# A change to a kernel

A Trainium2 kernel in raw Bass. Each change is traced through the code before it is run; then its result is given, and at the end why.

## The inputs

From the reference program:

~~~python
kernel_name = 'mk_adaln_d1_jaxref_r8_5e7944'
~~~

The reference program's inputs, by name, type and shape:

~~~text
L0_attn_x: float32 [16, 512, 128]
L0_attn_w_qkv: float32 [3072, 128]
L0_attn_w_out: float32 [128, 1024]
L0_ffn_Wqkv: float32 [384, 128]
L0_ffn_bqkv: float32 [384]
L0_ffn_Wo: float32 [128, 128]
L0_ffn_bo: float32 [128]
L0_ffn_g1: float32 [128]
L0_ffn_be1: float32 [128]
L0_ffn_g2: float32 [128]
L0_ffn_be2: float32 [128]
L0_ffn_Wg: float32 [8, 128]
L0_ffn_W1: float32 [8, 128, 512]
L0_ffn_b1: float32 [8, 512]
L0_ffn_W2: float32 [8, 512, 128]
L0_ffn_b2: float32 [8, 128]
L0_c: float32 [16, 128]
L0_wmod: float32 [128, 768]
~~~

## The kernel

This version passes the check below. Parts that the changes do not touch are left out, as marked.

~~~python
from contextlib import ExitStack
import concourse.bass as bass
from concourse import mybir
F32 = mybir.dt.float32
F32R = mybir.dt.float32r
BF = mybir.dt.bfloat16
I32 = mybir.dt.int32
U32 = mybir.dt.uint32
ALU = mybir.AluOpType
ACT = mybir.ActivationFunctionType
AX = mybir.AxisListType
P = 128
NB, T, C = 16, 512, 128
NH, G = 16, 8
NI = NB * G
NT = NB * T // P
NE, DF = 8, 512
NS = NT + NE
RW = 3 * C + 1
IX, XC, GC = C, C + 1, 2 * C + 1
STR = NB * T + P
OOB = 1 << 20
EPS = 1e-5
WK, NW = 96, T // 64
def program(nc, a, out, debug=None):
    x_d = a["x"].rearrange("(n p) c -> p n c", p=P)
    x1_d = nc.dram_tensor("x1_scratch", [T, NB, C], F32).ap()
    md_d = nc.dram_tensor("mod_scratch", [2, NB, 3 * C], F32).ap()
    xs_d = nc.dram_tensor("sorted_scratch", [NE * STR + NE * P, RW], F32).ap()
    top = ExitStack()
    with top:
        def sbt(ctx, name, shape, dt=F32):
            return ctx.enter_context(nc.sbuf_tensor(name, shape, dt))
        def sem(name):
            return top.enter_context(nc.semaphore(name))
        banks = [top.enter_context(nc.psum_tensor(f"bank{i}", [P, 512], F32)) for i in range(8)]
        ident = sbt(top, "ident", [P, P])
        identb = sbt(top, "identb", [P, P], BF)
        b1t = sbt(top, "b1t", [P, NE * 4])
        modp = sbt(top, "modp", [P, 3 * C])
        bc = sbt(top, "bc", [P, 6, C])
        wfa = sbt(top, "wfa", [P, 4 * C + NE + 3])
        con = sbt(top, "con", [P, 8 * NE + NS])
        rows = sbt(top, "rows", [P, NT], I32)
        trf = sbt(top, "trf", [P, 2 * P])
        bkf = sbt(top, "bkf", [P, P])
        s_l2 = sem("s_l2")
# ... lines 48 to 62 left out
        mv = sbt(p1, "mv", [P, 4, 2])
# ... lines 64 to 118 left out
        s_ln = sem("a_ln")
# ... lines 120 to 137 left out
        s_ve = sem("a_ve")
# ... lines 139 to 149 left out
        PJ, SC, TR, OB, ACC = banks[0:2], banks[2:4], banks[4:6], banks[6], banks[7]
        LS, LE, LT, LV, LO, LY = 2, 3, 4, 5, 6, 9
        SLOTS = NI + LY
# ... lines 153 to 163 left out
        def vd_count(n):
            return (32 if n % 4 == 3 else 48) * (n // 4 + 1)
# ... lines 166 to 168 left out
                def x_in(b):
                    sp.dma_start(xt[b % 4][:, :, :], x_d[:, 4 * b:4 * b + 4, :]).then_inc(s_x[b % 4], 16)
# ... lines 171 to 254 left out
                def to_columns(b):
                    dst = bank_of(("xn", b))
                    pe.wait_ge(s_xn, b + 1)
                    for j in range(4):
                        ins = pe.transpose(dst[:, j * P:(j + 1) * P], xn[:, j, :], ident[:, :])
                    ins.then_inc(s_pj, 1)
                def spread(b, dst):
                    pe.matmul(dst[:, 0:384], ident[0:NB, b:b + 1].to_broadcast([NB, P]), ms[:, 0, :], start=True, stop=True)\
                        .then_inc(s_mb, 1)
                def values(n):
                    b, h, j = n // 8, n // 4 % 2, n % 4
                    o = 2048 + 512 * h
                    dst = bank_of(("v", n))
                    x0, x1_ = (t[b % 2][:, j * P:(j + 1) * P] for t in (xh, xl))
                    if n % 8 == 0:
                        pe.wait_ge(s_wlo, 3)
                        pe.wait_ge(s_xl, b + 1)
                    pe.matmul(dst[:, :], x0, wh[:, o:o + 512], start=True, stop=False)
                    pe.matmul(dst[:, :], x0, wl[:, o:o + 512], start=False, stop=False)
                    pe.matmul(dst[:, :], x1_, wh[:, o:o + 512], start=False, stop=True).then_inc(s_pj, 1)
# ... lines 275 to 369 left out
                def link(ins):
                    n[0] += 1
                    ins.then_inc(s_dv, 1)
                    dve.wait_ge(s_dv, n[0])
                def layer_stats(b):
                    x = xt[b % 4]
                    dve.wait_ge(s_x[b % 4], 16 * (b // 4 + 1))
                    for j in range(4):
                        dve.bn_stats(st[:, j, :], x[:, j, :]).then_inc(s_st, 1)
                    dve.wait_ge(s_st, 8 * b + 4)
                    if b:
                        dve.wait_ge(s_hc, b)
                    for j in range(4):
                        dve.bn_aggr(mv[:, j, :], st[:, j, :]).then_inc(s_st, 1)
                def centre(b):
                    dve.wait_ge(s_ln, 2 * b + 2)
                    if b:
                        dve.wait_ge(s_xn, b)
                    for j in range(4):
                        ins = dve.tensor_scalar(hh[:, j, :], xt[b % 4][:, j, :], mv[:, j, 0:1], lnr[:, j:j + 1],
                                                ALU.subtract, ALU.mult)
                    ins.then_inc(s_hc, 1)
                def x_low(b):
                    dve.wait_ge(s_xh, b + 1)
                    dve.tensor_tensor(xl[b % 2][:, :], PJ[pj_use[("xn", b)] % 2][:, :], xh[b % 2][:, :].bitcast(F32),
                                      ALU.subtract).then_inc(s_xl, 1)
# ... lines 396 to 530 left out
                def scale(b):
                    pool.wait_ge(s_sq, 4 * b + 4)
                    if b:
                        pool.wait_ge(s_xn, b)
                    pool.tensor_scalar(rms[:, :], ssq[:, :], 1.0 / C, 1e-6, ALU.mult, ALU.add).then_inc(s_rm, 1)
                    pool.wait_ge(s_rm, 2 * b + 1)
                    pool.tensor_tensor(rms[:, :], rms[:, :], nhalf[:, :], ALU.pow).then_inc(s_rm, 1)
# ... lines 538 to 581 left out
                def squares(b):
                    act.wait_ge(s_hm, 2 * b + 2)
                    if b:
                        act.wait_ge(s_rm, 2 * b - 1)
                    for j in range(4):
                        if b or j:
                            act.wait_ge(s_sq, 4 * b + j)
                        act.activation(sq[:, :], hh[:, j, :], ACT.Square, accum_out=ssq[:, j:j + 1]).then_inc(s_sq, 1)
                def scaled(b):
                    act.wait_ge(s_rm, 2 * b + 2)
                    if b:
                        act.wait_ge(s_pj, pj_use[("xn", b - 1)] + 1)
                    for j in range(4):
                        ins = act.activation(xn[:, j, :], hh[:, j, :], ACT.Copy, scale=rms[:, j:j + 1])
                    ins.then_inc(s_xn, 1)
                def x_high(b):
                    u = pj_use[("xn", b)]
                    act.wait_ge(s_pj, u + 1)
                    if b >= 2:
                        act.wait_ge(s_pj, pj_use[("rope", 8 * (b - 2) + 7, 1)] + 1)
                    act.activation(xh[b % 2][:, :], PJ[u % 2][:, :], ACT.Copy).then_inc(s_xh, 1)
                def mod_out(b):
                    act.wait_ge(s_mb, b + 1)
                    act.activation(mod[:, b, :], banks[4 + b][:, 0:384], ACT.Copy).then_inc(s_mev, 1)
# ... lines 606 to 663 left out
        if debug == 1:
            return
        phase2(nc, a, out, top, sbt, sem, banks, x1_d, xs_d,
               (ident, identb, b1t, modp, bc, wfa, con, rows, trf, bkf, s_l2), debug)
def phase2(nc, a, out, top, sbt, sem, banks, x1_d, xs_d, keep, debug):
    ident, identb, b1t, modp, bc, wfa, con, rows, trf, bkf, s_l2 = keep
    NQ = NT // 4
    NR = 11
    rr = sbt(top, "rr", [P, 4 * NR, RW])
    w8 = con[:, 0:4 * NE].rearrange("p (j e) -> p j e", e=NE)
    ebase = con[:, 4 * NE:8 * NE].rearrange("p (j e) -> p j e", e=NE)
    steps = con[:, 8 * NE:]
# ... lines 676 to 678 left out
    gcol = sbt(top, "gcol", [P, 3])
    s_sca = [sem(f"s_sca{n}") for n in range(4)]
    p2 = ExitStack()
    wf, wfo, wg, fb = wfa[:, 0:3 * C], wfa[:, 3 * C:4 * C], wfa[:, 4 * C:4 * C + NE], wfa[:, 4 * C + NE:]
    gg = sbt(p2, "gg", [P, 2, C])
    blk_m = sbt(p2, "blkm", [P, 4, 32], BF)
    trb = sbt(p2, "trb", [P, 2 * P], BF)
    nhalf = sbt(p2, "fnh", [P, 8])
    hc = [sbt(p2, f"hc{n}", [P, 4, C]) for n in range(2)]
    h2 = [sbt(p2, f"h2{n}", [P, 4, C]) for n in range(7)]
    hT = [sbt(p2, f"hT{n}", [P, 4 * P]) for n in range(2)]
    qT = [sbt(p2, f"fq{n}", [P, 4 * P]) for n in range(2)]
    kT = [sbt(p2, f"fk{n}", [P, 4 * P]) for n in range(2)]
    va = [sbt(p2, f"fv{n}", [P, 4, C]) for n in range(3)]
# ... lines 693 to 696 left out
    ri = [sbt(p2, f"fri{n}", [P, 16]) for n in range(2)]
    pT = [sbt(p2, f"fpt{n}", [P, 4 * P]) for n in range(2)]
    oT = [sbt(p2, f"foT{n}", [P, 4 * P]) for n in range(2)]
    uu = [sbt(p2, f"uu{n}", [P, 4, C]) for n in range(2)]
    yT = sbt(p2, "yT", [P, 4 * P])
    lg = sbt(p2, "lg", [P, 4, NE])
    oh = [sbt(p2, f"oh{n}", [P, 4, NE], BF) for n in range(2)]
    sel = sbt(p2, "sel", [P, 4, NE])
    rk = sbt(p2, "rk", [P, 4, NE])
    top1 = sbt(p2, "top1", [P, 4])
    st = [sbt(p2, f"fst{n}", [P, 4, 6]) for n in range(2)]
    mv = [sbt(p2, f"fmv{n}", [P, 2, 4, 2]) for n in range(2)]
    rs = [sbt(p2, f"frs{n}", [P, 2, 4]) for n in range(2)]
# ... lines 710 to 714 left out
    s_ws = [sem("s_ws0"), sem("s_ws1")]
# ... lines 716 to 718 left out
    s_do = sem("s_do")
    s_eo = sem("s_eo")
    s_ao = sem("s_ao")
    s_b1 = sem("s_bn1")
    s_b2 = sem("s_bn2")
    s_ln = sem("s_ln")
    s_cn = sem("s_cn")
    s_cy = sem("s_cy")
    s_h2 = sem("s_h2")
    s_fl = [sem("s_fl0"), sem("s_fl1")]
    s_r = sem("s_r")
    s_he = sem("s_he")
    s_qe = sem("s_qe")
    s_ke = sem("s_ke")
    s_ve = sem("s_ve")
# ... lines 734 to 740 left out
    s_pe = sem("s_pe")
    s_pv = sem("s_fpv")
    s_oe = sem("s_oe")
    s_u = sem("s_u")
    s_ye = sem("s_ye")
    s_le = sem("s_le")
    s_pk = sem("s_pk")
    s_oh = sem("s_oh")
    s_rkd = sem("s_rkd")
    s_pl = sem("s_pl")
    s_sl = sem("s_sl")
    X, RING = banks[0:4], banks[4:8]
    FIRST, LAST = -3, NQ + 6
    order = []
    for s in range(FIRST, LAST):
        order += [w for w in (("t1", s), ("q", s), ("k", s), ("rk", s - 6), ("pt", s - 2), ("v", s), ("t3", s - 5),
                              ("lg", s - 5), ("wo", s - 3)) if 0 <= w[1] < NQ]
    r_use = {w: n for n, w in enumerate(order)}
    emptied = {"t1": s_he, "q": s_qe, "k": s_ke, "pt": s_pe, "v": s_ve, "t3": s_ye, "lg": s_le, "wo": s_u, "rk": s_rkd}
    def ring(*w):
        return RING[r_use[w] % 4]
    def quad(v):
        return 0 <= v < NQ
    def norms(s):
        return 4 * len([v for v in range(FIRST, s + 1) if quad(v + 2) or quad(v - 4)])
    w1s = [sbt(p2, f"w1s{n}", [P, DF]) for n in range(2)]
# ... lines 767 to 771 left out
    s_bx = sem("s_bx")
# ... lines 773 to 776 left out
    NG = 8
# ... lines 778 to 788 left out
    NX, NF = NR, 4
    xs = [rr[:, 4 * n:4 * n + 4, :] for n in range(NX)]
    yh = [sbt(p2, f"yh{n}", [P, 2 * P], BF) for n in range(2)]
    yl = [sbt(p2, f"yl{n}", [P, 2 * P], BF) for n in range(2)]
    hx, ux, zx, ox = va, h2[0:2], h2[2:4], h2[4:7]
    xst = [sbt(p2, f"xst{n}", [P, 4, 6]) for n in range(2)]
    xmv = [sbt(p2, f"xmv{n}", [P, 4, 2]) for n in range(2)]
    xrs = [sbt(p2, f"xrs{n}", [P, 4]) for n in range(2)]
# ... lines 797 to 816 left out
    TY, HB, MB = banks[0:2], banks[2:4], banks[4:8]
    NQX = NS // 4
    def expert_words(eng):
        return nc.values_load_multi_w_load_instructions(pki[0:1, :], [eng], min_val=0, max_val=NE ** NG - 1)[1]
    def expert(words, t):
        return (words[t // NG] >> (3 * (t % NG))) & (NE - 1)
    def quad_rows(u):
        k = 4 * (u % NR)
        return rr[:, k:k + 4, :]
    with nc.Block() as blk:
        @blk.sync
        def _(sp):
            for u in range(NQ):
                if u >= 3:
                    sp.wait_ge(s_b1, 8 * (u - 2))
                if u >= NR:
                    sp.wait_ge(s_sca[(u - NR) % 4], 64 * ((u - NR) // 4 + 1))
                    sp.wait_ge(s_cn, u - NR + 1)
                src = x1_d[32 * u:32 * u + 32].rearrange("(k t) b c -> (t b) k c", k=4)
                sp.dma_start(quad_rows(u)[:, :, XC:XC + C], src).then_inc(s_xq[u % 3], 16)
                if 3 <= u < NR + 3:
                    sp.wait_ge(s_po, 5)
                    sp.dma_start(quad_rows(u - 3)[:, :, GC:GC + C], gg[:, 0:1, :].to_broadcast([P, 4, C])).then_inc(s_fl[(u - 3) % 2], 16)
                if u == 3:
                    for e in range(2):
                        sp.dma_start(w1s[e][:, :], a["W1"][:, e * DF:(e + 1) * DF]).then_inc(s_ws[e], 16)
                if u == 6:
                    sp.dma_start(w2[:, :, :, :], a["W2"]).then_inc(s_l3, 16)
                    sp.dma_start(b2r[:, :], a["b2"]).then_inc(s_l3, 16)
            sp.wait_ge(s_pz, 2)
            sp.wait_ge(s_pad, 1)
            for e in range(NE // 2):
                row = sp.value_load(padi[0:1, e:e + 1], min_val=0, max_val=NE * STR - P)
                sp.dma_start(xs_d[bass.ds(row, P), :], pad[:, :]).then_inc(s_pd, 16)
            sp.wait_ge(s_pd, 16 * NE)
            for n in range(4):
                sp.wait_ge(s_sca[n], 16 * NT // 4)
            sp.wait_ge(s_te, 1)
            for q in range(NQX):
                if q >= NX:
                    sp.wait_ge(s_fin[(q - NX) % NF], 64 * ((q - NX) // NF + 1))
                for k in range(4):
                    row = sp.value_load(offi[0:1, 4 * q + k:4 * q + k + 1], min_val=0, max_val=NE * (STR + P) - P)
                    sp.dma_start(xs[q % NX][:, k, :], xs_d[bass.ds(row, P), :]).then_inc(s_xs[q % NX], 16)
        @blk.gpsimd
        def _(pool):
# ... lines 863 to 876 left out
            for s in range(FIRST, LAST):
                if quad(s + 2) or quad(s - 4):
# ... lines 879 to 884 left out
                        pool.wait_ge(s_cn, s + 1)
                    if quad(s - 6):
                        pool.wait_ge(s_cy, s - 5)
                    pool.tensor_scalar(r, m[:, :, :, 1], EPS, None, ALU.add).then_inc(s_ln, 1)
                    pool.tensor_scalar(z, m[:, :, :, 0], -1.0, None, ALU.mult).then_inc(s_ln, 1)
                    pool.wait_ge(s_ln, n + 2)
                    pool.tensor_tensor(r, r, nhalf[:, :].rearrange("p (a b) -> p a b", a=2), ALU.pow).then_inc(s_ln, 1)
                    pool.wait_ge(s_ln, n + 3)
                    pool.tensor_tensor(z, z, r, ALU.mult).then_inc(s_ln, 1)
# ... lines 894 to 902 left out
                    t = pp[u % 2][:, :, :].rearrange("p h (j k) -> p (h j) k", j=4)
                    pool.tensor_tensor(t, t, ri[u % 2][:, :].unsqueeze(2).to_broadcast([P, 16, 32]), ALU.mult)\
                        .then_inc(s_nm, 1)
                u = s - 6
                if quad(u):
                    pool.wait_ge(s_sl, u + 1)
                    pool.wait_ge(s_cy, u + 1)
                    pool.wait_ge(s_ix, u + 1)
                    pool.wait_ge(s_c0, u + 1)
# ... lines 912 to 918 left out
            def residual(q):
                pool.wait_ge(s_xs[q % NX], 64 * (q // NX + 1))
                if q >= 2:
                    pool.wait_ge(s_ux, q - 1)
                pool.tensor_tensor(yg[q % 2][:, :, :], xs[q % NX][:, :, 0:C], bc[:, 0:1, :].to_broadcast([P, 4, C]),
                                   ALU.mult).then_inc(s_yg, 1)
# ... lines 925 to 945 left out
        @blk.tensor
        def _(pe):
            def bank(*w):
                n = r_use[w]
                if n >= 4:
                    kind, v = order[n - 4]
                    pe.wait_ge(emptied[kind], v + 1)
                return RING[n % 4]
            pe.wait_ge(s_l2, 16 * 6)
            pe.transpose(X[0][:, 0:P], bc[:, 0, :], ident[:, :])
            pe.transpose(X[0][:, P:2 * P], bc[:, 1, :], ident[:, :])
            pe.transpose(X[0][:, 2 * P:3 * P], bc[:, 4, :], ident[:, :]).then_inc(s_eo, 1)
            pe.wait_ge(s_do, 7)
            pe.wait_ge(s_ao, 1)
            for s in range(FIRST, LAST):
                u = s
                if quad(u):
                    pe.wait_ge(s_h2, 2 * u + 2)
                    dst = bank("t1", u)
                    for j in range(4):
                        ins = pe.transpose(dst[:, j * P:(j + 1) * P], h2[u % 7][:, j, :], ident[:, :])
                    ins.then_inc(s_r, 1)
                u = s - 1
                if quad(u):
                    pe.wait_ge(s_qe, u + 1)
                    pe.wait_ge(s_ke, u + 1)
                    if u >= 2:
                        pe.wait_ge(s_oe, 4 * (u - 1))
                    for h in range(4):
                        pe.matmul(X[h][:, 0:P], identb[:, :], blk_m[:, :, :], start=True, stop=False, skip_group_check=True)
# ... lines 976 to 984 left out
                if quad(u):
                    pe.wait_ge(s_he, u + 1)
                    for kind, o in (("q", 0), ("k", C)):
                        pe.matmul(bank(kind, u)[:, :], wf[:, o:o + C], hT[u % 2][:, :], start=True, stop=True).then_inc(s_r, 1)
                u = s - 6
                if quad(u):
                    pe.wait_ge(s_oh, u + 1)
                    dst = bank("rk", u)
# ... lines 993 to 999 left out
                if quad(u):
                    pe.wait_ge(s_nm, u + 1)
                    dst = bank("pt", u)
                    for h in range(4):
                        ins = pe.transpose(dst[:, h * P:(h + 1) * P], pp[u % 2][:, h, :], ident[:, :])
                    ins.then_inc(s_r, 1)
                u = s
                if quad(u):
                    dst = bank("v", u)
                    for g in range(4):
                        ins = pe.matmul(dst[:, g * C:(g + 1) * C], hT[u % 2][:, g * P:(g + 1) * P], wf[:, 2 * C:],
                                        start=True, stop=True)
                    ins.then_inc(s_r, 1)
                u = s - 5
                if quad(u):
                    pe.wait_ge(s_cy, u + 1)
                    dst = bank("t3", u)
                    for j in range(4):
                        ins = pe.transpose(dst[:, j * P:(j + 1) * P], quad_rows(u)[:, j, 0:C], ident[:, :])
                    ins.then_inc(s_r, 1)
                u = s - 2
                if quad(u):
# ... lines 1022 to 1031 left out
                                                pT[u % 2][r, h * P + 32 * g:h * P + 32 * g + 32],
                                                start=True, stop=True, skip_group_check=True)
                    ins.then_inc(s_pv, 1)
                u = s - 5
                if quad(u):
                    pe.wait_ge(s_ye, u + 1)
                    dst = bank("lg", u)
                    for j in range(4):
                        ins = pe.matmul(dst[:, j * NE:(j + 1) * NE], yT[:, j * P:(j + 1) * P], wg, start=True, stop=True)
                    if u < NE:
                        pe.wait_ge(s_ws[u % 2], 16 * (u // 2 + 1))
                        for c in range(4):
                            ins = pe.matmul(dst[:, 4 * NE + c:4 * NE + c + 1], w1s[u % 2][:, c * P:(c + 1) * P],
                                            gcol[:, 1:2], start=True, stop=True)
                    ins.then_inc(s_r, 1)
                u = s - 3
                if quad(u):
                    pe.wait_ge(s_oe, 4 * u + 4)
                    dst = bank("wo", u)
                    for j in range(4):
                        ins = pe.matmul(dst[:, j * C:(j + 1) * C], oT[u % 2][:, j * P:(j + 1) * P], wfo,
                                        start=True, stop=True)
                    ins.then_inc(s_r, 1)
            pe.wait_ge(s_te, 1)
            def turn(r):
                q, k = divmod(r, 2)
                pe.wait_ge(s_xs[q % NX], 64 * (q // NX + 1))
                if r >= 2:
                    pe.wait_ge(s_yl, r - 1)
                for h in range(2):
                    ins = pe.transpose(TY[r % 2][:, h * P:(h + 1) * P], xs[q % NX][:, 2 * k + h, 0:C], ident[:, :])
                ins.then_inc(s_ty, 1)
            def up(t, e):
                r, h = divmod(t, 2)
                pe.wait_ge(s_yl, r + 1)
                if t >= 2:
                    pe.wait_ge(s_hx, t - 1)
                y0, y1 = (y[r % 2][:, h * P:(h + 1) * P] for y in (yh, yl))
                for c in range(4):
                    o = HB[t % 2][:, c * P:(c + 1) * P]
                    pe.matmul(o, w1h[:, bass.ds(e * DF + c * P, P)], y0, start=True, stop=False)
                    pe.matmul(o, w1h[:, bass.ds(e * DF + c * P, P)], y1, start=False, stop=False)
                    ins = pe.matmul(o, w1l[:, bass.ds(e * DF + c * P, P)], y0, start=False, stop=True)
                ins.then_inc(s_hm, 1)
            def down(t, e):
                q, k = divmod(t, 4)
                pe.wait_ge(s_hx, t + 1)
                if t >= 4:
                    pe.wait_ge(s_b2b, t - 3)
                for c in range(4):
                    ins = pe.matmul(MB[k][:, 0:C], hx[t % 3][:, c, :],
                                    w2f[:, bass.ds(e * DF + c * C, C)], start=(c == 0), stop=(c == 3))
                ins.then_inc(s_m2, 1)
# ... lines 1085 to 1097 left out
        def _(act):
            act.wait_ge(s_eo, 1)
            act.activation(gcol[:, 0:1], X[0][:, 0:1], ACT.Copy)
            act.activation(gcol[:, 1:2], X[0][:, P:P + 1], ACT.Copy)
            act.activation(gcol[:, 2:3], X[0][:, 2 * P:2 * P + 1], ACT.Copy, scale=-1.0).then_inc(s_ao, 1)
            for s in range(FIRST, LAST):
                e = s - 4
                if 2 <= e < NE:
                    act.wait_ge(s_wlo, e - 1)
                    act.wait_ge(s_bx, e - 1)
                    act.dma_start(w1s[e % 2][:, :], a["W1"][:, e * DF:(e + 1) * DF]).then_inc(s_ws[e % 2], 16)
                u = s
                if quad(u):
                    act.wait_ge(s_r, r_use[("t1", u)] + 1)
                    if u == 0:
                        act.wait_ge(s_ao, 1)
                    if u >= 2:
                        act.wait_ge(s_r, r_use[("v", u - 2)] + 1)
                    act.activation(hT[u % 2][:, :].rearrange("c (g j k) -> c j g k", g=4, j=4),
                                   ring("t1", u)[:, :].rearrange("c (j g k) -> c j g k", g=4, j=4), ACT.Identity,
                                   bias=gcol[:, 2:3]).then_inc(s_he, 1)
                u = s - 5
                if quad(u):
                    act.wait_ge(s_ln, norms(s - 1))
                    for j in range(4):
                        ins = act.activation(quad_rows(u)[:, j, 0:C], uu[u % 2][:, j, :], ACT.Identity,
                                             scale=rs[(s - 1) % 2][:, 1, j:j + 1], bias=nb[(s - 1) % 2][:, 1, j:j + 1])
                    ins.then_inc(s_cy, 1)
                u = s
                if quad(u):
                    act.wait_ge(s_r, r_use[("q", u)] + 1)
                    if u >= 2:
                        act.wait_ge(s_sc, u - 1)
                    act.activation(qT[u % 2][:, :], ring("q", u)[:, :], ACT.Identity, bias=fb[:, 0:1]).then_inc(s_qe, 1)
                u = s - 1
                if quad(u):
                    act.wait_ge(s_dd, 4 * u + 4)
# ... lines 1135 to 1137 left out
                u = s
                if quad(u):
                    act.wait_ge(s_r, r_use[("k", u)] + 1)
                    act.activation(kT[u % 2][:, :], ring("k", u)[:, :], ACT.Identity, bias=fb[:, 1:2]).then_inc(s_ke, 1)
                u = s - 2
                if quad(u):
                    act.wait_ge(s_r, r_use[("pt", u)] + 1)
                    if u >= 2:
                        act.wait_ge(s_pv, u - 1)
                    act.activation(pT[u % 2][:, :], ring("pt", u)[:, :], ACT.Copy).then_inc(s_pe, 1)
                u = s
                if quad(u):
                    act.wait_ge(s_r, r_use[("v", u)] + 1)
                    if u >= 3:
                        act.wait_ge(s_pv, u - 2)
                    act.activation(va[u % 3][:, :, :], ring("v", u)[:, :].rearrange("p (g c) -> p g c", g=4), ACT.Copy)\
                        .then_inc(s_ve, 1)
                u = s - 5
                if quad(u):
                    act.wait_ge(s_r, r_use[("t3", u)] + 1)
                    if u >= 1:
                        act.wait_ge(s_r, r_use[("lg", u - 1)] + 1)
                    act.activation(yT[:, :], ring("t3", u)[:, :], ACT.Identity, scale=gcol[:, 0:1], bias=gcol[:, 1:2])\
                        .then_inc(s_ye, 1)
                u = s + 2
                if quad(u):
                    act.wait_ge(s_ln, norms(s))
                    if u >= 2:
                        act.wait_ge(s_h2, 2 * u - 3)
# ... lines 1167 to 1171 left out
                if quad(u):
                    act.wait_ge(s_pv, u + 1)
                    if u >= 2:
                        act.wait_ge(s_r, r_use[("wo", u - 2)] + 1)
                    for j in range(4):
                        act.activation(oT[u % 2][:, j * P:(j + 1) * P], X[j][:, 0:P], ACT.Identity, bias=fb[:, 2:3])\
                            .then_inc(s_oe, 1)
                e = s - 5
                if 0 <= e < NE:
# ... lines 1181 to 1191 left out
            def high(r):
                act.wait_ge(s_ty, r + 1)
                if r >= 2:
                    act.wait_ge(s_hm, 2 * (r - 1))
                act.activation(yh[r % 2][:, :], TY[r % 2][:, 0:2 * P], ACT.Copy).then_inc(s_yh, 1)
# ... lines 1197 to 1211 left out
        def _(dve):
            def stats(src, k, u, m, done):
                if u:
                    dve.wait_ge(done, 8 * u)
                for j in range(4):
                    dve.bn_stats(st[k][:, j, :], src[:, j, :]).then_inc(done, 1)
                dve.wait_ge(done, 8 * u + 4)
                for j in range(4):
                    dve.bn_aggr(m[:, k, j, :], st[k][:, j, :]).then_inc(done, 1)
            def prepare():
                dve.wait_ge(s_l2, 16 * 6)
                dve.tensor_tensor(modp[:, 0:C], modp[:, 0:C], bc[:, 4, :], ALU.add).then_inc(s_do, 1)
                for g in range(4):
                    r = slice(32 * g, 32 * g + 32)
                    dve.tensor_copy(blk_m[r, :, :], bkf[r, r].unsqueeze(1).to_broadcast([32, 4, 32])).then_inc(s_do, 1)
                dve.tensor_copy(trb[:, :], trf[:, :]).then_inc(s_do, 1)
                dve.tensor_copy(carry[:, :], ebase[:, 0, :]).then_inc(s_do, 1)
            dve.wait_ge(s_po, 3)
            for s in range(FIRST, LAST):
                if s == FIRST + 1:
                    prepare()
                u = s - 4
                if quad(u):
                    dve.wait_ge(s_r, r_use[("wo", u)] + 1)
                    dve.wait_ge(s_h2, 2 * u + 2)
                    if u >= 2:
                        dve.wait_ge(s_cy, u - 1)
                    dve.tensor_tensor(uu[u % 2][:, :, :], ring("wo", u)[:, :].rearrange("p (j c) -> p j c", j=4),
                                      h2[u % 7][:, :, :], ALU.add).then_inc(s_u, 1)
                    dve.wait_ge(s_u, u + 1)
                    if u >= 2:
                        dve.wait_ge(s_ln, norms(s - 2))
                    stats(uu[u % 2], 1, u, mv[s % 2], s_b2)
                u = s - 1
                if quad(u):
                    dve.wait_ge(s_sc, u + 1)
# ... lines 1248 to 1257 left out
                                          ALU.subtract).then_inc(s_dd, 1)
                u = s + 1
                if quad(u):
                    v = h2[u % 7][:, :, :]
                    dve.wait_ge(s_cn, u + 1)
                    if u >= 7:
                        dve.wait_ge(s_u, u - 6)
# ... lines 1265 to 1276 left out
                    if u >= 2:
                        dve.wait_ge(s_nm, u - 1)
                    dve.reciprocal(ri[u % 2][:, :], sums[:, :]).then_inc(s_ri, 1)
                u = s - 6
                if quad(u):
                    k = ring("rk", u)[:, 0:5 * NE].rearrange("p (j e) -> p j e", e=NE)
                    dve.wait_ge(s_r, r_use[("rk", u)] + 1)
# ... lines 1284 to 1296 left out
                if quad(u):
                    dve.wait_ge(s_xq[u % 3], 16 * (u // 3 + 1))
                    if u >= 2:
                        dve.wait_ge(s_ln, norms(s - 1))
                    stats(quad_rows(u)[:, :, XC:XC + C], 0, u, mv[(s + 1) % 2], s_b1)
                u = s - 5
                if quad(u):
                    dve.wait_ge(s_r, r_use[("lg", u)] + 1)
                    if u >= 1:
                        dve.wait_ge(s_oh, u)
                    if u < NE:
                        dve.tensor_tensor(b1t[:, 4 * u:4 * u + 4], b1t[:, 4 * u:4 * u + 4],
                                          ring("lg", u)[:, 4 * NE:4 * NE + 4], ALU.add).then_inc(s_bx, 1)
                    dve.tensor_copy(lg[:, :, :], ring("lg", u)[:, 0:4 * NE].rearrange("p (j e) -> p j e", j=4))\
                        .then_inc(s_le, 1)
                    dve.wait_ge(s_le, u + 1)
                    dve.tensor_reduce(top1[:, :], lg[:, :, :], AX.X, ALU.max).then_inc(s_pk, 1)
                    dve.wait_ge(s_pk, 4 * u + 1)
                    dve.tensor_tensor(sel[:, :, :], lg[:, :, :], top1[:, :].unsqueeze(2).to_broadcast([P, 4, NE]),
# ... lines 1316 to 1336 left out
            def link(ins):
                n[0] += 1
                ins.then_inc(s_rt, 1)
                dve.wait_ge(s_rt, n[0])
# ... lines 1341 to 1365 left out
            def low(r):
                dve.wait_ge(s_yh, r + 1)
                if r >= 2:
                    dve.wait_ge(s_hm, 2 * (r - 1))
                dve.tensor_tensor(yl[r % 2][:, :], TY[r % 2][:, 0:2 * P], yh[r % 2][:, :], ALU.subtract)\
                    .then_inc(s_yl, 1)
# ... lines 1372 to 1420 left out
def _tables():
# ... lines 1422 to 1436 left out
    blk = np.tile(blk, (1, 4)).astype(np.float32)
    tri = (np.arange(P)[:, None] < np.arange(P)[None, :]).astype(np.float32)
    con = np.concatenate([np.tile(8.0 - np.arange(NE, dtype=np.float32), (P, 4)),
                          np.tile(float(STR) * np.arange(NE, dtype=np.float32), (P, 4)),
                          128.0 * np.arange(NS)[None, :] + np.arange(P)[:, None]], 1)
    p, n = np.arange(P)[:, None], np.arange(NT)[None, :]
    rows = ((p % NB) * T + 8 * n + p // NB).astype(np.int32)
# ... lines 1444 to 1463 left out
def kernel(**inputs):
# ... lines 1465 to 1471 left out
    args = {k: nc.dram_tensor(f"in_{k}", v.shape, _mybir.dt.from_np(v.dtype), kind="ExternalInput").ap()
            for k, v in data.items()}
    out = nc.dram_tensor("out_0", (NB * T, C), _mybir.dt.float32, kind="ExternalOutput").ap()
# ... lines 1475 to 1478 left out
~~~

## The check

Each version is built for the chip and then run in the instruction-level simulator with its race detector on. The run must end, and the outputs must be finite and agree with the reference within bounds. A version can fail by a data race, a semaphore race, a deadlock, NaN or inf, wrong values, a read of memory that it has not written, or a refusal by the build. The simulator fills memory that was never written with NaN and refuses most reads of bytes that still belong to an earlier tile. The race detector takes semaphore waits and drains, with what follows from them, as order. Queue order serves between TensorE's matmuls and transposes, except in the row-tile case below; on another engine it does not order a compute instruction's write after an earlier compute instruction's read, whatever the distance. It also counts as data races, when nothing orders them, two engines on one PSUM bank and 32-partition quadrant, reads included; two matmuls from different row tiles of one tiling mode into one bank and quadrant; and two Pool instructions in which different Q7 cores both read or both write the same 16 partitions, the cores being counted from each operand's start partition. A wait on an engine's compute instruction covers its earlier compute instructions. Most reads of SBUF or PSUM bytes last written under another tensor's name are refused, padding included.

## Change 1, to the kernel above

~~~diff
--- before.py
+++ after.py
@@ -33,7 +33,9 @@
             return ctx.enter_context(nc.sbuf_tensor(name, shape, dt))
         def sem(name):
             return top.enter_context(nc.semaphore(name))
-        banks = [top.enter_context(nc.psum_tensor(f"bank{i}", [P, 512], F32)) for i in range(8)]
+        banks = [top.enter_context(nc.psum_tensor(f"bank{i}", [P, 512], F32)) for i in range(4)]
+        wide = [top.enter_context(nc.psum_tensor(f"bank{4 + 2 * i}", [P, 1024], F32)) for i in range(2)]
+        banks += [wide[i // 2][:, 512 * (i % 2):512 * (i % 2) + 512] for i in range(4)]
         ident = sbt(top, "ident", [P, P])
         identb = sbt(top, "identb", [P, P], BF)
         b1t = sbt(top, "b1t", [P, NE * 4])
@@ -664,11 +666,12 @@
         if debug == 1:
             return
         phase2(nc, a, out, top, sbt, sem, banks, x1_d, xs_d,
-               (ident, identb, b1t, modp, bc, wfa, con, rows, trf, bkf, s_l2), debug)
+               (ident, identb, b1t, modp, bc, wfa, con, rows, trf, bkf, s_l2, wide), debug)
 def phase2(nc, a, out, top, sbt, sem, banks, x1_d, xs_d, keep, debug):
-    ident, identb, b1t, modp, bc, wfa, con, rows, trf, bkf, s_l2 = keep
+    ident, identb, b1t, modp, bc, wfa, con, rows, trf, bkf, s_l2, wide = keep
     NQ = NT // 4
     NR = 11
+    CE = C + NE
     rr = sbt(top, "rr", [P, 4 * NR, RW])
     w8 = con[:, 0:4 * NE].rearrange("p (j e) -> p j e", e=NE)
     ebase = con[:, 4 * NE:8 * NE].rearrange("p (j e) -> p j e", e=NE)
@@ -685,7 +688,7 @@
     trb = sbt(p2, "trb", [P, 2 * P], BF)
     nhalf = sbt(p2, "fnh", [P, 8])
     hc = [sbt(p2, f"hc{n}", [P, 4, C]) for n in range(2)]
-    h2 = [sbt(p2, f"h2{n}", [P, 4, C]) for n in range(7)]
+    h2 = [sbt(p2, f"h2{n}", [P, 4, CE]) for n in range(7)]
     hT = [sbt(p2, f"hT{n}", [P, 4 * P]) for n in range(2)]
     qT = [sbt(p2, f"fq{n}", [P, 4 * P]) for n in range(2)]
     kT = [sbt(p2, f"fk{n}", [P, 4 * P]) for n in range(2)]
@@ -697,8 +700,13 @@
     ri = [sbt(p2, f"fri{n}", [P, 16]) for n in range(2)]
     pT = [sbt(p2, f"fpt{n}", [P, 4 * P]) for n in range(2)]
     oT = [sbt(p2, f"foT{n}", [P, 4 * P]) for n in range(2)]
-    uu = [sbt(p2, f"uu{n}", [P, 4, C]) for n in range(2)]
-    yT = sbt(p2, "yT", [P, 4 * P])
+    uu = [sbt(p2, f"uu{n}", [P, 4, CE]) for n in range(2)]
+    wve = sbt(p2, "wve", [P, CE])
+    woe = sbt(p2, "woe", [P, CE])
+    woT = sbt(p2, "woT", [P, C])
+    wgs = sbt(p2, "wgs", [P, NE])
+    lgb = sbt(p2, "lgb", [P, NE])
+    fbn = sbt(p2, "fbn", [P, 3])
     lg = sbt(p2, "lg", [P, 4, NE])
     oh = [sbt(p2, f"oh{n}", [P, 4, NE], BF) for n in range(2)]
     sel = sbt(p2, "sel", [P, 4, NE])
@@ -742,7 +750,6 @@
     s_pv = sem("s_fpv")
     s_oe = sem("s_oe")
     s_u = sem("s_u")
-    s_ye = sem("s_ye")
     s_le = sem("s_le")
     s_pk = sem("s_pk")
     s_oh = sem("s_oh")
@@ -750,15 +757,27 @@
     s_pl = sem("s_pl")
     s_sl = sem("s_sl")
     X, RING = banks[0:4], banks[4:8]
-    FIRST, LAST = -3, NQ + 6
-    order = []
+    FIRST, LAST = -3, NQ + 5
+    r_use, r_pos, last_use, r_prev, pos = {}, {}, {}, {}, 0
     for s in range(FIRST, LAST):
-        order += [w for w in (("t1", s), ("q", s), ("k", s), ("rk", s - 6), ("pt", s - 2), ("v", s), ("t3", s - 5),
-                              ("lg", s - 5), ("wo", s - 3)) if 0 <= w[1] < NQ]
-    r_use = {w: n for n, w in enumerate(order)}
-    emptied = {"t1": s_he, "q": s_qe, "k": s_ke, "pt": s_pe, "v": s_ve, "t3": s_ye, "lg": s_le, "wo": s_u, "rk": s_rkd}
+        for kind, u in (("t1", s), ("q", s), ("k", s), ("rk", s - 5), ("pt", s - 2), ("v", s), ("wo", s - 3)):
+            if 0 <= u < NQ:
+                size = 2 if kind in ("v", "wo") else 1
+                pos += pos % size
+                held = [(pos + n) % 4 for n in range(size)]
+                r_use[kind, u], r_pos[kind, u] = len(r_use), pos % 4
+                r_prev[kind, u] = {last_use[n] for n in held if n in last_use}
+                last_use.update({n: (kind, u) for n in held})
+                pos += size
+    emptied = {"t1": s_he, "q": s_qe, "k": s_ke, "pt": s_pe, "v": s_ve, "wo": s_u, "rk": s_rkd}
     def ring(*w):
-        return RING[r_use[w] % 4]
+        return RING[r_pos[w]]
+    def pair(*w):
+        return wide[r_pos[w] // 2][:, :].rearrange("p (a b) -> p a b", a=2)
+    def blocks(*w):
+        return pair(*w)[:, :, 0:2 * CE].rearrange("p a (g c) -> p a g c", c=CE)
+    def halves(t):
+        return t.rearrange("p (a g) c -> p a g c", a=2)
     def quad(v):
         return 0 <= v < NQ
     def norms(s):
@@ -790,7 +809,7 @@
     xs = [rr[:, 4 * n:4 * n + 4, :] for n in range(NX)]
     yh = [sbt(p2, f"yh{n}", [P, 2 * P], BF) for n in range(2)]
     yl = [sbt(p2, f"yl{n}", [P, 2 * P], BF) for n in range(2)]
-    hx, ux, zx, ox = va, h2[0:2], h2[2:4], h2[4:7]
+    hx, (ux, zx, ox) = va, ([t[:, :, 0:C] for t in h2[a:b]] for a, b in ((0, 2), (2, 4), (4, 7)))
     xst = [sbt(p2, f"xst{n}", [P, 4, 6]) for n in range(2)]
     xmv = [sbt(p2, f"xmv{n}", [P, 4, 2]) for n in range(2)]
     xrs = [sbt(p2, f"xrs{n}", [P, 4]) for n in range(2)]
@@ -885,6 +904,7 @@
                         pool.wait_ge(s_cn, s + 1)
                     if quad(s - 6):
                         pool.wait_ge(s_cy, s - 5)
+                        pool.wait_ge(s_le, 2 * (s - 6) + 1)
                     pool.tensor_scalar(r, m[:, :, :, 1], EPS, None, ALU.add).then_inc(s_ln, 1)
                     pool.tensor_scalar(z, m[:, :, :, 0], -1.0, None, ALU.mult).then_inc(s_ln, 1)
                     pool.wait_ge(s_ln, n + 2)
@@ -903,7 +923,7 @@
                     t = pp[u % 2][:, :, :].rearrange("p h (j k) -> p (h j) k", j=4)
                     pool.tensor_tensor(t, t, ri[u % 2][:, :].unsqueeze(2).to_broadcast([P, 16, 32]), ALU.mult)\
                         .then_inc(s_nm, 1)
-                u = s - 6
+                u = s - 5
                 if quad(u):
                     pool.wait_ge(s_sl, u + 1)
                     pool.wait_ge(s_cy, u + 1)
@@ -946,29 +966,36 @@
         @blk.tensor
         def _(pe):
             def bank(*w):
-                n = r_use[w]
-                if n >= 4:
-                    kind, v = order[n - 4]
+                for kind, v in sorted(r_prev[w]):
                     pe.wait_ge(emptied[kind], v + 1)
-                return RING[n % 4]
+                return ring(*w)
             pe.wait_ge(s_l2, 16 * 6)
             pe.transpose(X[0][:, 0:P], bc[:, 0, :], ident[:, :])
             pe.transpose(X[0][:, P:2 * P], bc[:, 1, :], ident[:, :])
-            pe.transpose(X[0][:, 2 * P:3 * P], bc[:, 4, :], ident[:, :]).then_inc(s_eo, 1)
-            pe.wait_ge(s_do, 7)
+            pe.transpose(X[0][:, 2 * P:3 * P], bc[:, 4, :], ident[:, :])
+            pe.transpose(X[1][:, 0:P], wfo, ident[:, :]).then_inc(s_eo, 1)
             pe.wait_ge(s_ao, 1)
+            pe.matmul(X[2][:, 0:NE], gcol[:, 0:1].to_broadcast([P, P]), wg, start=True, stop=True)
+            pe.matmul(X[2][:, NE:2 * NE], gcol[:, 1:2].to_broadcast([P, P]), wg, start=True, stop=True)
+            for k in range(3):
+                ins = pe.matmul(X[2][:, 2 * NE + k:2 * NE + k + 1], wf[:, k * C:(k + 1) * C], gcol[:, 2:3], start=True, stop=True)
+            ins.then_inc(s_eo, 1)
+            pe.wait_ge(s_do, 13)
+            pe.matmul(X[3][:, 0:NE], woT[:, :], wve[:, C:], start=True, stop=True).then_inc(s_eo, 1)
             for s in range(FIRST, LAST):
                 u = s
                 if quad(u):
                     pe.wait_ge(s_h2, 2 * u + 2)
                     dst = bank("t1", u)
                     for j in range(4):
-                        ins = pe.transpose(dst[:, j * P:(j + 1) * P], h2[u % 7][:, j, :], ident[:, :])
+                        ins = pe.transpose(dst[:, j * P:(j + 1) * P], h2[u % 7][:, j, 0:C], ident[:, :])
                     ins.then_inc(s_r, 1)
                 u = s - 1
                 if quad(u):
                     pe.wait_ge(s_qe, u + 1)
                     pe.wait_ge(s_ke, u + 1)
+                    if u == 0:
+                        pe.wait_ge(s_do, 14)
                     if u >= 2:
                         pe.wait_ge(s_oe, 4 * (u - 1))
                     for h in range(4):
@@ -986,7 +1013,7 @@
                     pe.wait_ge(s_he, u + 1)
                     for kind, o in (("q", 0), ("k", C)):
                         pe.matmul(bank(kind, u)[:, :], wf[:, o:o + C], hT[u % 2][:, :], start=True, stop=True).then_inc(s_r, 1)
-                u = s - 6
+                u = s - 5
                 if quad(u):
                     pe.wait_ge(s_oh, u + 1)
                     dst = bank("rk", u)
@@ -1005,17 +1032,11 @@
                     ins.then_inc(s_r, 1)
                 u = s
                 if quad(u):
-                    dst = bank("v", u)
+                    bank("v", u)
+                    dst = blocks("v", u)
                     for g in range(4):
-                        ins = pe.matmul(dst[:, g * C:(g + 1) * C], hT[u % 2][:, g * P:(g + 1) * P], wf[:, 2 * C:],
+                        ins = pe.matmul(dst[:, g // 2, g % 2, :], hT[u % 2][:, g * P:(g + 1) * P], wve[:, :],
                                         start=True, stop=True)
-                    ins.then_inc(s_r, 1)
-                u = s - 5
-                if quad(u):
-                    pe.wait_ge(s_cy, u + 1)
-                    dst = bank("t3", u)
-                    for j in range(4):
-                        ins = pe.transpose(dst[:, j * P:(j + 1) * P], quad_rows(u)[:, j, 0:C], ident[:, :])
                     ins.then_inc(s_r, 1)
                 u = s - 2
                 if quad(u):
@@ -1032,24 +1053,19 @@
                                                 pT[u % 2][r, h * P + 32 * g:h * P + 32 * g + 32],
                                                 start=True, stop=True, skip_group_check=True)
                     ins.then_inc(s_pv, 1)
-                u = s - 5
-                if quad(u):
-                    pe.wait_ge(s_ye, u + 1)
-                    dst = bank("lg", u)
+                u = s - 3
+                if quad(u):
+                    pe.wait_ge(s_oe, 4 * u + 4)
+                    bank("wo", u)
+                    dst = blocks("wo", u)
+                    e = u - 2
+                    if 0 <= e < NE:
+                        pe.wait_ge(s_ws[e % 2], 16 * (e // 2 + 1))
+                        for c in range(4):
+                            pe.matmul(pair("wo", u)[:, 0, 2 * CE + c:2 * CE + c + 1], w1s[e % 2][:, c * P:(c + 1) * P],
+                                      gcol[:, 1:2], start=True, stop=True)
                     for j in range(4):
-                        ins = pe.matmul(dst[:, j * NE:(j + 1) * NE], yT[:, j * P:(j + 1) * P], wg, start=True, stop=True)
-                    if u < NE:
-                        pe.wait_ge(s_ws[u % 2], 16 * (u // 2 + 1))
-                        for c in range(4):
-                            ins = pe.matmul(dst[:, 4 * NE + c:4 * NE + c + 1], w1s[u % 2][:, c * P:(c + 1) * P],
-                                            gcol[:, 1:2], start=True, stop=True)
-                    ins.then_inc(s_r, 1)
-                u = s - 3
-                if quad(u):
-                    pe.wait_ge(s_oe, 4 * u + 4)
-                    dst = bank("wo", u)
-                    for j in range(4):
-                        ins = pe.matmul(dst[:, j * C:(j + 1) * C], oT[u % 2][:, j * P:(j + 1) * P], wfo,
+                        ins = pe.matmul(dst[:, j // 2, j % 2, :], oT[u % 2][:, j * P:(j + 1) * P], woe[:, :],
                                         start=True, stop=True)
                     ins.then_inc(s_r, 1)
             pe.wait_ge(s_te, 1)
@@ -1099,36 +1115,35 @@
             act.wait_ge(s_eo, 1)
             act.activation(gcol[:, 0:1], X[0][:, 0:1], ACT.Copy)
             act.activation(gcol[:, 1:2], X[0][:, P:P + 1], ACT.Copy)
-            act.activation(gcol[:, 2:3], X[0][:, 2 * P:2 * P + 1], ACT.Copy, scale=-1.0).then_inc(s_ao, 1)
+            act.activation(gcol[:, 2:3], X[0][:, 2 * P:2 * P + 1], ACT.Copy, scale=-1.0)
+            act.activation(woT[:, :], X[1][:, 0:P], ACT.Copy).then_inc(s_ao, 1)
             for s in range(FIRST, LAST):
                 e = s - 4
                 if 2 <= e < NE:
                     act.wait_ge(s_wlo, e - 1)
-                    act.wait_ge(s_bx, e - 1)
+                    act.wait_ge(s_r, r_use["wo", e] + 1)
                     act.dma_start(w1s[e % 2][:, :], a["W1"][:, e * DF:(e + 1) * DF]).then_inc(s_ws[e % 2], 16)
                 u = s
                 if quad(u):
                     act.wait_ge(s_r, r_use[("t1", u)] + 1)
-                    if u == 0:
-                        act.wait_ge(s_ao, 1)
                     if u >= 2:
                         act.wait_ge(s_r, r_use[("v", u - 2)] + 1)
-                    act.activation(hT[u % 2][:, :].rearrange("c (g j k) -> c j g k", g=4, j=4),
-                                   ring("t1", u)[:, :].rearrange("c (j g k) -> c j g k", g=4, j=4), ACT.Identity,
-                                   bias=gcol[:, 2:3]).then_inc(s_he, 1)
+                    act.activation(hT[u % 2][:, :], ring("t1", u)[:, :], ACT.Copy).then_inc(s_he, 1)
                 u = s - 5
                 if quad(u):
                     act.wait_ge(s_ln, norms(s - 1))
                     for j in range(4):
-                        ins = act.activation(quad_rows(u)[:, j, 0:C], uu[u % 2][:, j, :], ACT.Identity,
+                        ins = act.activation(quad_rows(u)[:, j, 0:C], uu[u % 2][:, j, 0:C], ACT.Identity,
                                              scale=rs[(s - 1) % 2][:, 1, j:j + 1], bias=nb[(s - 1) % 2][:, 1, j:j + 1])
                     ins.then_inc(s_cy, 1)
                 u = s
                 if quad(u):
                     act.wait_ge(s_r, r_use[("q", u)] + 1)
+                    if u == 0:
+                        act.wait_ge(s_do, 12)
                     if u >= 2:
                         act.wait_ge(s_sc, u - 1)
-                    act.activation(qT[u % 2][:, :], ring("q", u)[:, :], ACT.Identity, bias=fb[:, 0:1]).then_inc(s_qe, 1)
+                    act.activation(qT[u % 2][:, :], ring("q", u)[:, :], ACT.Identity, bias=fbn[:, 0:1]).then_inc(s_qe, 1)
                 u = s - 1
                 if quad(u):
                     act.wait_ge(s_dd, 4 * u + 4)
@@ -1138,7 +1153,7 @@
                 u = s
                 if quad(u):
                     act.wait_ge(s_r, r_use[("k", u)] + 1)
-                    act.activation(kT[u % 2][:, :], ring("k", u)[:, :], ACT.Identity, bias=fb[:, 1:2]).then_inc(s_ke, 1)
+                    act.activation(kT[u % 2][:, :], ring("k", u)[:, :], ACT.Identity, bias=fbn[:, 1:2]).then_inc(s_ke, 1)
                 u = s - 2
                 if quad(u):
                     act.wait_ge(s_r, r_use[("pt", u)] + 1)
@@ -1150,15 +1165,8 @@
                     act.wait_ge(s_r, r_use[("v", u)] + 1)
                     if u >= 3:
                         act.wait_ge(s_pv, u - 2)
-                    act.activation(va[u % 3][:, :, :], ring("v", u)[:, :].rearrange("p (g c) -> p g c", g=4), ACT.Copy)\
-                        .then_inc(s_ve, 1)
-                u = s - 5
-                if quad(u):
-                    act.wait_ge(s_r, r_use[("t3", u)] + 1)
-                    if u >= 1:
-                        act.wait_ge(s_r, r_use[("lg", u - 1)] + 1)
-                    act.activation(yT[:, :], ring("t3", u)[:, :], ACT.Identity, scale=gcol[:, 0:1], bias=gcol[:, 1:2])\
-                        .then_inc(s_ye, 1)
+                    act.activation(halves(va[u % 3][:, :, :]), blocks("v", u)[:, :, :, 0:C], ACT.Copy)
+                    act.activation(halves(h2[u % 7][:, :, C:]), blocks("v", u)[:, :, :, C:], ACT.Copy).then_inc(s_ve, 1)
                 u = s + 2
                 if quad(u):
                     act.wait_ge(s_ln, norms(s))
@@ -1174,7 +1182,8 @@
                     if u >= 2:
                         act.wait_ge(s_r, r_use[("wo", u - 2)] + 1)
                     for j in range(4):
-                        act.activation(oT[u % 2][:, j * P:(j + 1) * P], X[j][:, 0:P], ACT.Identity, bias=fb[:, 2:3])\
+                        act.activation(oT[u % 2][:, :].rearrange("c (g j k) -> c j g k", g=4, j=4)[:, j],
+                                       X[j][:, 0:P].rearrange("c (g k) -> c g k", g=4), ACT.Identity, bias=fbn[:, 2:3])\
                             .then_inc(s_oe, 1)
                 e = s - 5
                 if 0 <= e < NE:
@@ -1226,22 +1235,39 @@
                     dve.tensor_copy(blk_m[r, :, :], bkf[r, r].unsqueeze(1).to_broadcast([32, 4, 32])).then_inc(s_do, 1)
                 dve.tensor_copy(trb[:, :], trf[:, :]).then_inc(s_do, 1)
                 dve.tensor_copy(carry[:, :], ebase[:, 0, :]).then_inc(s_do, 1)
+                dve.tensor_copy(wve[:, 0:C], wf[:, 2 * C:]).then_inc(s_do, 1)
+                dve.tensor_copy(woe[:, 0:C], wfo).then_inc(s_do, 1)
+            def gate():
+                dve.wait_ge(s_eo, 2)
+                dve.tensor_scalar(wgs[:, :], wg, gcol[:, 0:1], None, ALU.mult).then_inc(s_do, 1)
+                dve.tensor_copy(lgb[:, :], X[2][:, NE:2 * NE]).then_inc(s_do, 1)
+                dve.tensor_tensor(fbn[:, :], fb, X[2][:, 2 * NE:2 * NE + 3], ALU.add).then_inc(s_do, 1)
+                dve.wait_ge(s_do, 12)
+                dve.scalar_tensor_tensor(out=wve[:, C:], in0=X[2][:, 0:NE], scalar=-1.0 / C, in1=wgs[:, :],
+                                         op0=ALU.mult, op1=ALU.add).then_inc(s_do, 1)
+                dve.wait_ge(s_eo, 3)
+                dve.tensor_copy(woe[:, C:], X[3][:, 0:NE]).then_inc(s_do, 1)
             dve.wait_ge(s_po, 3)
+            prepare()
             for s in range(FIRST, LAST):
                 if s == FIRST + 1:
-                    prepare()
+                    gate()
                 u = s - 4
                 if quad(u):
                     dve.wait_ge(s_r, r_use[("wo", u)] + 1)
                     dve.wait_ge(s_h2, 2 * u + 2)
                     if u >= 2:
                         dve.wait_ge(s_cy, u - 1)
-                    dve.tensor_tensor(uu[u % 2][:, :, :], ring("wo", u)[:, :].rearrange("p (j c) -> p j c", j=4),
-                                      h2[u % 7][:, :, :], ALU.add).then_inc(s_u, 1)
+                    e = u - 2
+                    if 0 <= e < NE:
+                        dve.tensor_tensor(b1t[:, 4 * e:4 * e + 4], b1t[:, 4 * e:4 * e + 4],
+                                          pair("wo", u)[:, 0, 2 * CE:2 * CE + 4], ALU.add).then_inc(s_bx, 1)
+                    dve.tensor_tensor(halves(uu[u % 2][:, :, :]), blocks("wo", u), halves(h2[u % 7][:, :, :]), ALU.add)\
+                        .then_inc(s_u, 1)
                     dve.wait_ge(s_u, u + 1)
                     if u >= 2:
                         dve.wait_ge(s_ln, norms(s - 2))
-                    stats(uu[u % 2], 1, u, mv[s % 2], s_b2)
+                    stats(uu[u % 2][:, :, 0:C], 1, u, mv[s % 2], s_b2)
                 u = s - 1
                 if quad(u):
                     dve.wait_ge(s_sc, u + 1)
@@ -1258,7 +1284,7 @@
                                           ALU.subtract).then_inc(s_dd, 1)
                 u = s + 1
                 if quad(u):
-                    v = h2[u % 7][:, :, :]
+                    v = h2[u % 7][:, :, 0:C]
                     dve.wait_ge(s_cn, u + 1)
                     if u >= 7:
                         dve.wait_ge(s_u, u - 6)
@@ -1277,7 +1303,7 @@
                     if u >= 2:
                         dve.wait_ge(s_nm, u - 1)
                     dve.reciprocal(ri[u % 2][:, :], sums[:, :]).then_inc(s_ri, 1)
-                u = s - 6
+                u = s - 5
                 if quad(u):
                     k = ring("rk", u)[:, 0:5 * NE].rearrange("p (j e) -> p j e", e=NE)
                     dve.wait_ge(s_r, r_use[("rk", u)] + 1)
@@ -1299,17 +1325,17 @@
                     if u >= 2:
                         dve.wait_ge(s_ln, norms(s - 1))
                     stats(quad_rows(u)[:, :, XC:XC + C], 0, u, mv[(s + 1) % 2], s_b1)
-                u = s - 5
-                if quad(u):
-                    dve.wait_ge(s_r, r_use[("lg", u)] + 1)
+                u = s - 4
+                if quad(u):
+                    dve.wait_ge(s_ln, norms(s))
                     if u >= 1:
                         dve.wait_ge(s_oh, u)
-                    if u < NE:
-                        dve.tensor_tensor(b1t[:, 4 * u:4 * u + 4], b1t[:, 4 * u:4 * u + 4],
-                                          ring("lg", u)[:, 4 * NE:4 * NE + 4], ALU.add).then_inc(s_bx, 1)
-                    dve.tensor_copy(lg[:, :, :], ring("lg", u)[:, 0:4 * NE].rearrange("p (j e) -> p j e", j=4))\
+                    dve.tensor_tensor(lg[:, :, :], uu[u % 2][:, :, C:], rs[s % 2][:, 1, :].unsqueeze(2).to_broadcast([P, 4, NE]),
+                                      ALU.mult).then_inc(s_le, 1)
+                    dve.wait_ge(s_le, 2 * u + 1)
+                    dve.tensor_tensor(lg[:, :, :], lg[:, :, :], lgb[:, :].unsqueeze(1).to_broadcast([P, 4, NE]), ALU.add)\
                         .then_inc(s_le, 1)
-                    dve.wait_ge(s_le, u + 1)
+                    dve.wait_ge(s_le, 2 * u + 2)
                     dve.tensor_reduce(top1[:, :], lg[:, :, :], AX.X, ALU.max).then_inc(s_pk, 1)
                     dve.wait_ge(s_pk, 4 * u + 1)
                     dve.tensor_tensor(sel[:, :, :], lg[:, :, :], top1[:, :].unsqueeze(2).to_broadcast([P, 4, NE]),
~~~

### Trace

1. Hunks in order, facts only.
- `banks`: four 512-column tensors, plus `wide`, two 1024-column tensors sliced into banks[4:8].
- `CE = C + NE` = 136. `h2` (7) and `uu` (2) widen to CE. New `wve`, `woe`, `woT`, `wgs`, `lgb`, `fbn`. `yT` and `s_ye` go.
- LAST becomes NQ+5. The ring loses t3 and lg; `v` and `wo` take two aligned slots; `r_prev` lists earlier holders.
- `ux/zx/ox` become `[:, :, 0:C]` views of `h2`.
- Pool: a wait on `s_le` before rewriting rs; scatter index moves to s-5.
- PE: setup matmuls in X[2], X[3]; rk at s-5; `v` and `wo` 136 wide; the W1 matmuls move into `wo`.
- ACT: `woT`, plain `hT` copy, `fbn` biases, a split `v` evacuation, a permuted `oT`.
- DVE: `prepare()` earlier, `gate()`, `b1t` add in the wo block, logits from `uu`.

2. PSUM shape. Four 2 KiB tensors plus two of 4 KiB total 16 KiB per partition. Each matmul writes `dst[:, g // 2, g % 2, :]`, columns 0..135 or 136..271 of one half; the W1 columns are 272..275 of half 0. No matmul crosses a bank. Only DVE and ACT reads span two banks, and the Trainium skill's advanced details allow reading multiple PSUM banks in one instruction. The four-dimensional patterns are partition plus three free dims.

3. Does a later `start=True` spoil the W1 columns? The skill's PSUM page says first_mm clears bits, not data. Each W1 matmul is a complete group, so nothing accumulates afterwards and the values stay.

4. Ring in steady state, starting at slot 0: t1 0, q 1, k 2, rk 3, pt 0, position 5 skips to 6, v 2-3, wo 0-1. The next iteration starts at slot 2: t1 2, q 3, k 0, rk 1, pt 2, v 0-1, wo 2-3. `held` covers both slots, and a skipped slot keeps its `last_use`. Here v(s) waits for k(s) and rk(s-5), wo(s-3) for pt(s-2) and q(s), and k(s+1) and rk for wo(s-3). The W1 columns are read before the `s_u` increment on the same DVE queue, so `s_u` covers that read too.

5. Is there a cycle? PE k(s) needs `s_u` for s-4, the first DVE block at s. That block needs wo(s-4), from PE at s-1, and `s_cy` from ACT at s-1. PE v(s) needs DVE rk(s-5) at s, whose PE input precedes v. PE rk(s-5) needs oh(s-5), made by DVE at s-1. DVE logits at s wait `norms(s)`; Pool's norm s needs s_b2 from the first DVE block at s, s_b1 from s-1, `s_cy` from ACT s-1 and `s_le` from DVE s-2. The printed waits have no cycle.

6. Last trips: s = NQ+4 gives u = NQ-1 for cy, rk and the scatter. Logits end at NQ+3. The shortened loop loses nothing printed.

7. Setup counts. `prepare` makes 1+4+1+1+2 = 9 increments of `s_do`; `gate` makes 10, 11, 12, then 13, then 14. PE's 13 therefore covers `wve` whole; DVE waits `s_eo` 3 only after issuing 13, so PE can proceed. Score matmuls at u=0 wait 14, so DVE has left X[2] and X[3]. ACT waits 12 before reading `fbn`. DVE waits 12 itself, covering `wgs` and `lgb`. ACT wrote `gcol` and `woT` before `s_ao`, and PE waits for it.

8. ACT drops its own `s_ao` wait. Could it read its own `gcol` unordered later? It waits t1(0) through `s_r`, and PE issued that after `pe.wait_ge(s_ao, 1)`. That chain orders any later ACT read.

9. Operands of `gate`: `scalar_tensor_tensor` has one PSUM input and one SBUF input, within the one-PSUM-tensor rule. `fbn` and the `uu` add are the same. All outputs are fp32.

10. Layout. `hT` was (g j k) and is now (j g k). Scores, `pT` and `va` address a block by first and second index, so the swap relabels blocks. The second-index rows choose `X[j]`, the first its 32-column block. The new `oT` write lands at first*128 + second*32 + k, which is tile, partition block, k. `v` row p of block j is then token (j, p), as `h2[:, j, C:]` requires. The score lines and `_tables` are partly omitted; the printed `np.tile(blk, (1, 4))` and `blk_m` copies show nothing against equal blocks.

11. Algebra. wve's tail is g*wg - S/C, S being X[2][:,0:8]. Its product with uu is the centred projection. X[3] is Wo times that tail, from `woT`. Multiplying by rs and adding beta*wg gives the old logits. `fbn` is fb minus W transposed times bc4; the value part moves through normalised attention as a constant. The reordering changes fp32 rounding only; a near tie in routing is a small risk.

12. New columns of `h2`: is ACT's write ordered with DVE's read? DVE waits wo(u), PE waited `s_oe` 4u+4, and that ACT instruction follows the tail copy in its queue. Reuse at u+7: ACT reached t1(u+7) through `s_h2`, which follows DVE's `dve.wait_ge(s_u, u - 6)`. Both directions hold.

13. `uu` tail reads precede the write two quads later; DVE has waited `s_le` 2u+1 in between. The in-place `lg` add has that wait as well. For rs, Pool at s overwrites norm s-2, read by logits s-6; `s_le` 2(s-6)+1 is that multiply.

14. W1 staging. wo(u) uses e=u-2. ACT reloads e only after wo(e), which read e-2, and after `s_wlo` e-1. PE at e+5 needs the DMA that ACT issues at e+4. `s_bx` still totals eight. Lines 1181 to 1191 are omitted, so a wait there on `s_bx` cannot be judged.

15. Space: h2 +896, uu +256, wve and woe +1088, woT +512, wgs and lgb +64, fbn +12, yT -2048, net +780 bytes per partition. The total cannot be formed.

16. Weighing: no printed line gives a fault. The riskiest new access is DVE's read of `h2[..., C:]`, written by ACT; it is closed by `pe.wait_ge(s_oe, 4 * u + 4)` ahead of wo. Residual risk lies in the omitted expert-weight lines, space and routing ties. The forecast is a pass.

Verdict before the run: it passes the check (chance of passing: 83 in 100).

### Result

The version passed the check. It also gave the right result on a Trainium2 chip.

## Why change 1 passed

A near version deadlocked:

~~~text
DeadlockException: Deadlock detected!
simulate(): machine quiescent with 36 timeline(s) still parked — deadlock:
  core 0 I-17982: parked on SemWait { wait: SyncWait { sync_type: semaphore, id: 186, ant_name: Some("s_bn1"), wait_mode: sem_ge_imm, wait_value: Some(16), wait_reg: None }, receive_overhead_ns: 0 }
  core 0 I-19145: parked on SemWait { wait: SyncWait { sync_type: semaphore, id: 186, ant_name: Some("s_bn1"), wait_mode: sem_ge_imm, wait_value: Some(16), wait_reg: None }, receive_overhead_ns: 35 }
[cut]
~~~

From that version to this one (the hunks that bear on the fault; 3 others are left out):

~~~diff
--- before.py
+++ after.py
@@ -981,5 +981,5 @@
                 ins = pe.matmul(X[2][:, 2 * NE + k:2 * NE + k + 1], wf[:, k * C:(k + 1) * C], gcol[:, 2:3], start=True, stop=True)
             ins.then_inc(s_eo, 1)
-            pe.wait_ge(s_do, 14)
+            pe.wait_ge(s_do, 13)
             pe.matmul(X[3][:, 0:NE], woT[:, :], wve[:, C:], start=True, stop=True).then_inc(s_eo, 1)
             for s in range(FIRST, LAST):
@@ -996,5 +996,5 @@
                     pe.wait_ge(s_ke, u + 1)
                     if u == 0:
-                        pe.wait_ge(s_do, 15)
+                        pe.wait_ge(s_do, 14)
                     if u >= 2:
                         pe.wait_ge(s_oe, 4 * (u - 1))
@@ -1244,5 +1243,5 @@
                 dve.tensor_copy(lgb[:, :], X[2][:, NE:2 * NE]).then_inc(s_do, 1)
                 dve.tensor_tensor(fbn[:, :], fb, X[2][:, 2 * NE:2 * NE + 3], ALU.add).then_inc(s_do, 1)
-                dve.wait_ge(s_do, 13)
+                dve.wait_ge(s_do, 12)
                 dve.scalar_tensor_tensor(out=wve[:, C:], in0=X[2][:, 0:NE], scalar=-1.0 / C, in1=wgs[:, :],
                                          op0=ALU.mult, op1=ALU.add).then_inc(s_do, 1)
~~~

The easiest place to break was the setup count on `s_do`. `prepare()` now gives 1 + 4 + 1 + 1 + 2 = 9 increments. `gate()` gives three more before `dve.wait_ge(s_do, 12)`, so the wait is met by exactly what precedes it. The `scalar_tensor_tensor` is the 13th. PE's `pe.wait_ge(s_do, 13)` then releases the `X[3]` matmul, whose `s_eo` increment lets DVE make the 14th.

The near version had `dve.wait_ge(s_do, 13)` at a count of 12, and the 13th increment was the instruction behind that wait. DVE stopped in `gate()` at `s == FIRST + 1`, before the second quad's stats, so `s_bn1` stayed at 8. The message's two timelines parked on `s_bn1` at 16 are likely the sync queue, whose `sp.wait_ge(s_b1, 8 * (u - 2))` asks 16 at u = 4, and Pool's norm wait, which is left out. They are victims, not the cause.

Two more waits could not have been met: PE's 14 precedes the `s_eo` increment that the 14th needs, and PE's 15 exceeds the total of 14 (not run separately). The rule that a wait needs increments obtainable without passing it comes from the code; the message shows the stop. The passing version also ran correctly on a Trainium2 chip.

The trace in hindsight. The forecast was right. Step 7 decided it: it counted 9, then 10 to 12, 13 and 14, and checked that DVE asks for `s_eo` 3 only after issuing 13. Recounting gives the same numbers. Step 15's net of 780 bytes recounts correctly. The result settles the doubts about space, routing ties and the omitted expert-weight lines that might wait on `s_bx`. Step 10 rested partly on omitted score lines and `_tables`, and step 5's `s_b1` and `s_b2` waits on Pool are in omitted lines; the pass bears both out.

To carry over. When setup work on a counting semaphore is split or moved, recount the increments ahead of every wait, and check that none of those needed lies behind that wait or behind another engine's wait that cannot be met until that wait has passed.
